# A change to a kernel

A Trainium2 kernel in raw Bass. Each change is traced through the code before it is run; then its result is given, and at the end why.

## The inputs

From the reference program:

~~~python
kernel_name = 'mk_conv_attn_hybrid_d2_conv_nchw256_r4_ddac19'
~~~

The reference program's inputs, by name, type and shape:

~~~text
x: float32 [4, 64, 56, 56]
L0_conv_w1c: float32 [32, 64]
L0_conv_b1c: float32 [32]
L0_conv_w2c: float32 [32, 64]
L0_conv_b2c: float32 [32]
L0_conv_w3c: float32 [64, 64]
L0_conv_b3c: float32 [64]
L0_conv_bn1_g: float32 [32]
L0_conv_bn1_b: float32 [32]
L0_conv_bn1_m: float32 [32]
L0_conv_bn1_v: float32 [32]
L0_conv_cw1: float32 [32, 32]
L0_conv_bn2_g: float32 [32]
L0_conv_bn2_b: float32 [32]
L0_conv_bn2_m: float32 [32]
L0_conv_bn2_v: float32 [32]
L0_conv_cw2: float32 [8, 32]
L0_conv_cw2_b: float32 [8]
L1_attn_att_w: float32 [192]
L1_attn_z_w: float32 [64, 128]
L1_attn_z_b: float32 [64]
L1_attn_r_w: float32 [64, 128]
L1_attn_r_b: float32 [64]
L1_attn_f_w: float32 [64, 128]
L1_attn_f_b: float32 [64]
L1_ffn_Wg: float32 [64, 8]
L1_ffn_bg: float32 [8]
L1_ffn_W1: float32 [8, 64, 256]
L1_ffn_b1: float32 [8, 256]
L1_ffn_W2: float32 [8, 256, 64]
L1_ffn_b2: float32 [8, 64]
~~~

## The kernel

This version passes the check below. Parts that the changes do not touch are left out, as marked.

~~~python
from contextlib import ExitStack
import numpy as np
import concourse.bass as bass
from concourse import mybir
F32 = mybir.dt.float32
F16 = mybir.dt.float16
ALU = mybir.AluOpType
ACT = mybir.ActivationFunctionType
AX = mybir.AxisListType
B, C, H, W = 4, 64, 56, 56
PIX = H * W
PAIRS = B // 2
# ... lines 13 to 15 left out
NH, SP = 8, 8
NQ = 4
ROWS = 8
CH = ROWS * W
NCH = H // ROWS
# ... lines 21 to 30 left out
    at, out = 0, {}
# ... lines 32 to 42 left out
def conv_prepare(nc, x, consts, tok_c, cst, tok, x1, x2p, x3st, x3_dram, x3_sent):
    with ExitStack() as ctx:
        def sb(name, shape, dt=F32):
            return ctx.enter_context(nc.sbuf_tensor(name, shape, dt))
        def sem(name):
            return ctx.enter_context(nc.semaphore(name))
# ... lines 49 to 54 left out
        var = sb("cp_var", [128, PAIRS])
# ... lines 56 to 60 left out
        psx = ctx.enter_context(nc.psum_tensor("cp_psx", [128, 2, 4, BANK], F32))
# ... lines 62 to 80 left out
        def mat(name, i=0, n=128):
            a = CONV_COLS[name][0] + i * n
            return cst[:, a:a + n]
# ... lines 84 to 106 left out
                def link(ins):
                    n[0] += 1
                    ins.then_inc(dve, 1)
                    v.wait_ge(dve, n[0])
# ... lines 111 to 200 left out
def conv_main(nc, x, cst, front, win, x3_dram, x3_sent, conv_out, tres_in, last_in, early_added):
    with ExitStack() as ctx:
# ... lines 203 to 206 left out
        def sem(name):
            return ctx.enter_context(nc.semaphore(name))
        QCH = CH // NQ
        EXT = QCH // 2
        ND, RING = 3, 18
        diff = sb("cm_diff", [128, ND, NQ, CH])
        hid = sb("cm_hid", [128, 2, B, CH])
        lg = sb("cm_lg", [128, RING, CH])
# ... lines 215 to 254 left out
        def mat(name, n=128):
            a = CONV_COLS[name][0]
            return cst[:, a:a + n]
# ... lines 258 to 521 left out
TT = 128
NT = -(-PIX // TT)
LAST = PIX - (NT - 1) * TT
GROUP = 4
NG = -(-NT // GROUP)
E, HID = 8, 256
HT = E * HID // 128
EP = E // 2
# ... lines 530 to 536 left out
TVEC = {n: i for i, n in enumerate(["keep", "one", "wa", "wb", "wc", "bz", "br", "bf"])}
# ... lines 538 to 541 left out
def columns_of(k):
    return slice(k * CH, (k + 1) * CH) if isinstance(k, int) else bass.ds(k * CH, CH)
def tile_tokens(n):
    return TT if n < NT - 1 else LAST
def group_tiles(g):
    return range(GROUP * g, min(NT, GROUP * (g + 1)))
def attention(nc, tok, tres, xa, xhat, xT, xs, vh, vl, wa, attn, early_added, last_in, t1_dram, in_t, rden_dram):
    with ExitStack() as ctx:
# ... lines 550 to 553 left out
        def sem(name):
            return ctx.enter_context(nc.semaphore(name))
# ... lines 556 to 561 left out
        DP, DN = 16, CH // 16
# ... lines 563 to 571 left out
        halves = sb("at_halves", [DP, 2, DN])
        den = sb("at_den", [DP, DN])
        var = sb("at_var", [128, PAIRS, 2 * NT])
# ... lines 575 to 577 left out
        sq = flat[:, 0:NT * 128].rearrange("p (n c) -> p n c", c=128)
        hi = [attn[:, B - PAIRS + t, :].bitcast(F16)[:, 0:PIX] for t in range(PAIRS)]
        lo = [attn[:, B - PAIRS + t, :].bitcast(F16)[:, PIX:2 * PIX] for t in range(PAIRS)]
# ... lines 581 to 593 left out
        var_done = sem("at_var_done")
# ... lines 595 to 598 left out
        back_out = sem("at_back_out")
        hi_done = sem("at_hi_done")
        ready = sem("at_ready")
        chain = sem("at_chain")
        split = sem("at_split")
# ... lines 604 to 617 left out
        exp_done = sem("at_exp_done")
        sum_done = sem("at_sum_done")
# ... lines 620 to 626 left out
        def mat(name, i=0, n=128):
            a = TOK_COLS[name][0] + i * n
            return tok[:, a:a + n]
# ... lines 630 to 646 left out
        def before(b, q, n):
# ... lines 648 to 650 left out
        def back_bank(t, g):
            if t == 0:
                return ps_a if g % 2 else ps_m[:, RB - 1, :]
            return ps_s[:, 1, g % 2, :]
        def sum_rows(m):
            return slice(64, 128) if m % 2 == 0 else slice(0, 64)
        def group_rows(g):
            return tile_tokens(group_tiles(g)[-1])
# ... lines 659 to 663 left out
        with nc.Block() as block:
            @block.sync
            def _(sp):
# ... lines 667 to 670 left out
                def stack(t):
                    sp.wait_ge(stored[t], 16)
                    sp.wait_ge(split, NG + t)
                    for i in range(2):
                        part = slice(64 * i, 64 * i + 64)
                        sp.dma_start(xs[0:64, 2 * t + i, :], hi[t][part, :]).then_inc(spread[2 * t + i], 16)
                        sp.dma_start(xs[64:128, 2 * t + i, :], lo[t][part, :]).then_inc(spread[2 * t + i], 16)
# ... lines 678 to 734 left out
            def _(pe):
# ... lines 736 to 811 left out
                def body(b, q, i, par):
# ... lines 813 to 858 left out
            def _(act):
# ... lines 860 to 863 left out
                def body(b, q, i, par):
# ... lines 865 to 890 left out
                def turn_out(t, g):
                    tiles = group_tiles(g)
                    w = group_rows(g)
                    here = slice(tiles[0], tiles[-1] + 1)
# ... lines 895 to 901 left out
                def turn_back_out(t, g):
                    at = group_columns(g)
                    bank = back_bank(t, g)[:, 0:at.stop - at.start]
                    act.wait_ge(back, t * NG + g + 1)
                    act.copy(xhat[:, t, at], bank).then_inc(back_out, 1)
                    if t == 0:
                        act.activation(hi[t][:, at], bank, ACT.Identity, bias=vec("one"),
                                       scale=vec("keep")).then_inc(hi_done, 1)
                def first_half(t):
                    act.wait_ge(back_out, (t + 1) * NG)
                    act.activation(hi[t], xhat[:, t, :], ACT.Identity, bias=vec("one"),
                                   scale=vec("keep")).then_inc(hi_done, 1)
# ... lines 914 to 923 left out
            def _(v):
                n = [0]
                def link(ins):
                    n[0] += 1
                    ins.then_inc(chain, 1)
                    v.wait_ge(chain, n[0])
# ... lines 930 to 936 left out
                def by_row(tile, g):
                    tiles = group_tiles(g)
                    return tile[0:group_rows(g), tiles[0]:tiles[-1] + 1, :].rearrange("p n (i c) -> p (n i) c", i=2)
                def add(t):
# ... lines 941 to 949 left out
                def normalize(t, g):
                    at = by_row(xT[:, t, :, :], g)
                    v.wait_ge(rstd_done, t * NG + g + 1)
                    v.tensor_tensor(at, at, rstd[0:group_rows(g), t, rows(g)].unsqueeze(2).broadcast_to(list(at.shape)),
                                    ALU.mult).then_inc(normed, 1)
                def lower(g):
                    at = group_columns(g)
                    v.wait_ge(hi_done, g + 1)
                    v.scalar_tensor_tensor(out=lo[0][:, at], in0=back_bank(0, g)[:, 0:at.stop - at.start],
                                           scalar=vec("keep"), in1=hi[0][:, at], op0=ALU.mult,
                                           op1=ALU.subtract).then_inc(split, 1)
                def second_half(t):
                    v.wait_ge(hi_done, NG + t)
                    v.scalar_tensor_tensor(out=lo[t], in0=xhat[:, t, :], scalar=vec("keep"), in1=hi[t],
                                           op0=ALU.mult, op1=ALU.subtract).then_inc(split, 1)
# ... lines 965 to 974 left out
                for i in range(2):
                    part = slice(64 * i, 64 * i + 64)
# ... lines 977 to 980 left out
                for i in range(2):
                    part = slice(64 * i, 64 * i + 64)
                    v.tensor_copy(proj[part, i, 63:64], vec("wa")[part])
# ... lines 984 to 998 left out
                def block_out(n, par):
                    v.wait_ge(sum_done, n * SL + SL)
                    v.wait_ge(divided, n + 1)
                    v.tensor_copy(stage[:, par, :], ps_a[:, 0:CH]).then_inc(sums_out, 1)
                def invert(n):
                    v.wait_ge(gathered, (n + 1) * 32)
                    v.tensor_tensor(den[:, :], halves[:, 0, :], halves[:, 1, :], ALU.add).then_inc(den_summed, 1)
                    v.wait_ge(den_summed, n + 1)
                    v.reciprocal(den[:, :], den[:, :]).then_inc(inverted, 1)
                def body(b, q, i, par):
                    step = (b, q) if isinstance(q, int) else None
                    for e in range(RO):
                        if b < B:
                            v.wait_ge(rough_done, i * RO + e + 1)
                            v.tensor_reduce(mpart[:, e // NCH, e % NCH:e % NCH + 1], ps_m[0:NORM, e % RB, 0:CH],
                                            AX.X, ALU.max).then_inc(rough_max, 1)
# ... lines 1015 to 1027 left out
                    if b < B:
                        v.wait_ge(rough_max, i * RO + RO)
                        v.tensor_reduce(mtop[:, :], mpart[:, :, :], AX.X, ALU.max).then_inc(top_done, 1)
# ... lines 1031 to 1040 left out
def gates_and_experts(nc, tok, ffn_c, wa, xhat, xT, attn, tres, in_t, t1_dram, out):
    with ExitStack() as ctx:
        def sb(name, shape, dt=F32):
            return ctx.enter_context(nc.sbuf_tensor(name, shape, dt))
        def sem(name):
            return ctx.enter_context(nc.semaphore(name))
        R = NT * 2
        NHB = 8
# ... lines 1049 to 1056 stand in the diff
        wt = sb("wt", [128, PAIRS, PIX], F16)
        hb = sb("ge_hb", [128, 2])
        var = sb("ge_var", [128, R])
        rstd = sb("ge_rstd", [128, R])
        mhalf = sb("ge_mhalf", [128, R])
        lg = sb("ge_lg", [128, R, E])
        eq = sb("ge_eq", [128, R, E])
        one1 = sb("ge_one1", [128, R, E])
        best = sb("ge_best", [128, 4, R])
        hid = sb("ge_hid", [128, NHB, CH])
        wide = sb("ge_wide", [128, CH])
        part = sb("ge_part", [128, EP, CH])
# ... lines 1069 to 1083 stand in the diff
            return hidden_banks(b, k)[j % len(hidden_banks(b, k))]
        def back_bank(t, g):
            return ps[:, 4] if t == 0 else ps_n[:, 0]
# ... lines 1087 to 1091 left out
        tanh_done = sem("ge_tanh_done")
        used = sem("ge_used")
        dve = sem("ge_dve")
        wt_zero = sem("ge_wt_zero")
# ... lines 1096 to 1099 left out
        var_done = sem("ge_var_done")
        rstd_done = sem("ge_rstd_done")
        normed = sem("ge_normed")
        back = sem("ge_back")
# ... lines 1104 to 1113 stand in the diff
        w_out = sem("ge_w_out")
        h_done = sem("ge_h_done")
# ... lines 1116 to 1119 left out
        part_done = sem("ge_part_done")
        sum_done = sem("ge_sum_done")
        total_done = sem("ge_total_done")
        res_done = sem("ge_res_done")
        sent = sem("ge_sent")
        def mat(name, i=0, n=128):
            cols, tile = (FFN_COLS, ffn) if name in FFN_COLS else (TOK_COLS, tok)
            a = cols[name][0] + i * n
            return tile[:, a:a + n]
        def vec(name):
            a = TOK_COLS["tvec"][0] + TVEC[name]
            return tok[:, a:a + 1]
        def group_rows(g):
# ... lines 1133 to 1147 stand in the diff
                        k = pair * 2 + i
                        body(b, k, b * NCH + k, (b, pair * 2 + i - 1))
        with nc.Block() as block:
            @block.sync
# ... lines 1152 to 1164 stand in the diff
                                 tres[64 * i:64 * i + 64, b // 2, columns_of(k)]).then_inc(sent, 16)
                units(sp, body)
                sp.wait_ge(sent, 16 * UNITS)
            @block.tensor
# ... lines 1169 to 1179 stand in the diff
                def gate_sums(n):
                    (t, k), j = divmod(n // 3, NCH), n % 3
                    pe.wait_ge(input_done, n + 1)
# ... lines 1183 to 1189 stand in the diff
                def turn(t, g):
                    at, n = tokens_of(g)
                    pe.wait_ge(used, t * NCH + min(NCH, -(-(at + n) // CH)))
# ... lines 1193 to 1199 stand in the diff
                                        tres[:, t, n * TT:n * TT + w], mat("centre"), start=True, stop=True)
# ... lines 1201 to 1207 stand in the diff
                        ins = pe.transpose(back_bank(t, g)[:, (n % GROUP) * TT:(n % GROUP) * TT + w],
                                           xT[0:w, t, n, :], mat("ident")[0:w, 0:w])
                    ins.then_inc(back, 1)
                def logits(t, g):
                    pe.wait_ge(back_out, t * NG + g + 1)
# ... lines 1213 to 1219 left out
                def turn_weights(t, g):
                    pe.wait_ge(w_done, t + 1)
                    if g >= 2:
                        pe.wait_ge(w_out, t * NG + g - 1)
                    for n in group_tiles(g):
                        w = tile_tokens(n)
                        ins = pe.transpose(ps_n[0:16, g % 2, n % GROUP * TT:n % GROUP * TT + w],
# ... lines 1227 to 1258 stand in the diff
                    ep = j // HP2
                    n, a, h = order(ep)[j % HP2]
                    if j % HP2 == 0 and (before or ep >= 2):
                        pe.wait_ge(part_done, u * EP + ep - 1)
                    pe.wait_ge(gelu_done, u * HT + j + 1)
                    ins = pe.matmul(ps_o[64 * a:64 * a + 64, ep % 2, 0:CH], mat("w2", n, C), hid[:, j % NHB, :],
                                    start=(h == 0), stop=(h == 1), tile_position=(0, 64 * a))
# ... lines 1266 to 1271 stand in the diff
                    pe.matmul(ps_w[:, 0:CH], spread16[:, s * 128:(s + 1) * 128], wt[:, b // 2, columns_of(k)],
                              start=True, stop=True).then_inc(wide_done, 1)
                def body(b, k, u, before):
# ... lines 1275 to 1281 stand in the diff
                        for h, w in enumerate((w1h, w1l)):
# ... lines 1283 to 1292 stand in the diff
                        for j in group:
                            hidden(j)
# ... lines 1295 to 1298 left out
                        for j in group:
                            if j >= HP2:
                                outer(j - HP2, u, before)
                            elif before:
                                outer(HT - HP2 + j, u - 1, True)
                        if HP2 + 2 in group and before:
# ... lines 1305 to 1311 stand in the diff
                    pe.matmul(ps_t[64 * i:64 * i + 64, 0:CH], mat("fold", 0, C), total[:, 1, :], start=True,
# ... lines 1313 to 1319 stand in the diff
                    outer(j, UNITS - 1, True)
                fold(B - 1, UNITS - 1)
            @block.scalar
            def _(act):
# ... lines 1324 to 1332 stand in the diff
                    tiles = group_tiles(g)
                    w = group_rows(g)
                    here = slice(tiles[0], tiles[-1] + 1)
# ... lines 1336 to 1387 stand in the diff
                    for j in range(HT):
                        n = order(j // HP2)[j % HP2][0]
                        act.wait_ge(h_done, u * HT + j + 1)
                        if before or j >= NHB:
                            act.wait_ge(o_done, u * EP + j // HP2 - 1)
# ... lines 1393 to 1400 stand in the diff
                n_dve = [0]
                def link(ins):
                    n_dve[0] += 1
                    ins.then_inc(dve, 1)
                    v.wait_ge(dve, n_dve[0])
# ... lines 1406 to 1412 stand in the diff
                    link(v.scalar_tensor_tensor(out=f, in0=f, scalar=1.0, in1=z, op0=ALU.add, op1=ALU.mult))
                    link(v.tensor_tensor(r, r, f, ALU.add))
                    v.scalar_tensor_tensor(out=tres[:, t, at], in0=r, scalar=0.5, in1=tres[:, t, at],
                                           op0=ALU.mult, op1=ALU.add).then_inc(used, 1)
                def by_row(tile, g):
                    tiles = group_tiles(g)
                    return tile[0:group_rows(g), tiles[0]:tiles[-1] + 1, :].rearrange("p n (i c) -> p (n i) c", i=2)
# ... lines 1420 to 1426 stand in the diff
                    at = by_row(xT[:, t, :, :], g)
# ... lines 1428 to 1436 stand in the diff
                        p = TT if a == 0 else LAST
                        bg = mat("bg", 0, 2 * E)[0:p].unsqueeze(1).broadcast_to([p, w - a, 2 * E])
                        ins = v.tensor_tensor(lg[0:p, 2 * a:2 * w, :].rearrange("p (n i) e -> p n (i e)", i=2),
                                              logit_bank(t)[0:p, 16 * a:16 * w].rearrange("p (n c) -> p n c", c=16),
                                              bg, ALU.add)
# ... lines 1442 to 1466 stand in the diff
                def weights_out(t, g):
                    at, n = tokens_of(g)
                    v.wait_ge(w_half, t * NG + g + 1)
                    v.tensor_tensor(wt[32:48, t, at:at + n], ps_n[0:16, g % 2, 0:n], wt[0:16, t, at:at + n],
                                    ALU.subtract).then_inc(w_out, 1)
# ... lines 1472 to 1517 stand in the diff
                        if before or ep >= 1:
                            v.wait_ge(part_done, u * EP + ep)
                        v.tensor_copy(wide[:, :], ps_w[:, 0:CH]).then_inc(wide_out, 1)
                        v.wait_ge(o_done, u * EP + ep + 1)
                        v.wait_ge(wide_out, u * EP + ep + 1)
                        if ep == 1 and before:
                            residual(*before, u - 1)
                        if before:
                            v.wait_ge(sum_done, u * 3)
# ... lines 1527 to 1534 stand in the diff
                    v.wait_ge(total_done, u + 1)
                    v.tensor_tensor(at, at, ps_t[64 * i:64 * i + 64, 0:CH], ALU.add).then_inc(res_done, 1)
# ... lines 1537 to 1539 left out
            def _(pool):
                def root(t, g):
                    w = group_rows(g)
# ... lines 1543 to 1578 stand in the diff
    tok = np.zeros((128, TOK_N), f)
# ... lines 1580 to 1582 left out
        at = cols[name][0] + i * a.shape[1]
# ... lines 1584 to 1621 left out
    v[:, TVEC["wa"]] = np.tile(a[:C], 2)
# ... lines 1623 to 1628 left out
def build(nc, x, conv_c, tok_c, ffn_c, out):
# ... lines 1630 to 1633 left out
    with ExitStack() as whole:
# ... lines 1635 to 1641 left out
        wa = sb("wa", [128, 3 * C])
# ... lines 1643 to 1655 left out
        xhat = second_window(win)
        with nc.sbuf_tensor("attn", [128, B, PIX], F32) as attn:
# ... lines 1658 to 1666 left out
        at = CONV_COLS[name][0] + i * a.shape[1]
# ... lines 1668 to 1723 left out
~~~

## The check

Each version is built for the chip and then run in the instruction-level simulator with its race detector on. The run must end, and the outputs must be finite and agree with the reference within bounds. A version can fail by a data race, a semaphore race, a deadlock, NaN or inf, wrong values, a read of memory that it has not written, or a refusal by the build. The simulator fills memory that was never written with NaN and refuses most reads of bytes that still belong to an earlier tile.

## Change 1, to the kernel above

~~~diff
--- before.py
+++ after.py
@@ -1049,8 +1049,11 @@
         NB = PAIRS * NCH
         UNITS = B * NCH
         HP2 = HT // EP
-        WIDE_AT = 5
-        TURN_D, BACK_D = 2, 5
+        HALF = 4 * GROUP * TT
+        EARLY, SECOND_AT, WIDE_AT = 2, 6, 12
+        PLAIN = NCH + EARLY
+        TURN_D, BACK_D = 3, 6
+        FRONT = NG + BACK_D + 1
         ffn = sb("ffn", [128, FFN_N])
         w1h = sb("w1h", [128, E * HID], F16)
         w1l = sb("w1l", [128, E * HID], F16)
@@ -1069,15 +1072,27 @@
         total = sb("ge_total", [128, 2, CH])
         spread16 = sb("ge_spread16", [128, 2 * EP * 128], F16)
         ps = ctx.enter_context(nc.psum_tensor("ge_ps", [128, 8, BANK], F32))
-        g3 = hid[:, 0:6, :].rearrange("p (g j) n -> p g j n", j=3)
         own = [attn[:, 2 * t:2 * t + 2, :].rearrange("p b n -> p (b n)") for t in range(PAIRS)]
-        sq = [own[t][:, 0:NT * 128].rearrange("p (n c) -> p n c", c=128) for t in range(PAIRS)]
+        spent = own[0][:, PIX:PIX + 6 * CH].rearrange("p (j n) -> p j n", n=CH)
+        sq = [own[t][:, 0:(NT - 1) * 128].rearrange("p (n c) -> p n c", c=128) for t in range(PAIRS)]
         own16 = [own[t].bitcast(F16).rearrange("p (b n) -> p b n", b=4) for t in range(PAIRS)]
         hi = [own16[t][:, 2, :] for t in range(PAIRS)]
         lo = [own16[t][:, 3, :] for t in range(PAIRS)]
         ps_o, ps_w, ps_t, ps_n = ps[:, 2:4], ps[:, 4], ps[:, 5], ps[:, 6:8]
         def narrow(b, k):
-            return b == 0 and k < WIDE_AT
+            return b < 2 and b * NCH + k < WIDE_AT
+        def gate_tile(t, k, j):
+            if t == 0:
+                return hid[:, 3 * (k % 2) + j, :]
+            if k == 0:
+                return part[:, j, :]
+            if k == 1:
+                return total[:, j - 1, :] if j else part[:, EP - 1, :]
+            return spent[:, 3 * (k % 2) + j, :]
+        def gate_bank(n):
+            return ps[:, n % 4] if n < 3 * PLAIN else ps_n[:, n % 2]
+        def cut(p):
+            return slice(0, HALF) if p == 0 else slice(HALF, PIX)
         def hidden_banks(b, k):
             return (0, 1) if narrow(b, k) else (0, 1, 6, 7)
         def hidden_bank(b, k, j):
@@ -1104,10 +1119,10 @@
         back_out = sem("ge_back_out")
         hi_done = sem("ge_hi_done")
         split = sem("ge_split")
-        stacked = [sem(f"ge_stacked{t}") for t in range(PAIRS)]
+        stacked = [[sem(f"ge_stacked{t}{p}") for p in range(2)] for t in range(PAIRS)]
         logits_done = sem("ge_logits_done")
         diff_done = sem("ge_diff_done")
-        exp_done = sem("ge_exp_done")
+        share_done = sem("ge_share_done")
         w_done = sem("ge_w_done")
         w_turned = sem("ge_w_turned")
         w_half = sem("ge_w_half")
@@ -1133,15 +1148,18 @@
             return tile_tokens(group_tiles(g)[-1])
         def rows_of(g):
             return slice(2 * GROUP * g, min(R, 2 * GROUP * (g + 1)))
+        def squares(t, g):
+            at = group_tiles(g)[0] if g < NG - 1 else 0
+            return sq[t][0:group_rows(g), at:at + len(group_tiles(g)), :]
         def tokens_of(g):
             tiles = group_tiles(g)
             return tiles[0] * TT, sum(tile_tokens(n) for n in tiles)
         def order(ep):
             return [((2 * ep + a) * 2 + h, a, h) for h in range(2) for a in range(2)]
         def units(eng, body):
-            for k in range(NCH):
-                body(0, k, k, (0, k - 1) if k else None)
-            for b in range(1, B):
+            for u in range(2 * NCH):
+                body(*divmod(u, NCH), u, divmod(u - 1, NCH) if u else None)
+            for b in range(2, B):
                 body(b, 0, b * NCH, (b - 1, NCH - 1))
                 with eng.Fori(0, NCH // 2) as pair:
                     for i in (1, 2):
@@ -1152,13 +1170,19 @@
             def _(sp):
                 sp.dma_start(ffn[:, :], ffn_c).then_inc(ffn_in, 16)
                 sp.dma_start(tres[:, 1, :], t1_dram[1]).then_inc(in_t[1], 16)
-                for t in range(PAIRS):
-                    sp.wait_ge(split, t + 1)
+                def stack(t, p):
+                    sp.wait_ge(split, t * NG + (4 if p == 0 else NG))
+                    at = cut(p)
                     for i in range(2):
                         part_i = slice(64 * i, 64 * i + 64)
-                        sp.dma_start(own16[t][0:64, i, :], hi[t][part_i, :]).then_inc(stacked[t], 16)
-                        sp.dma_start(own16[t][64:128, i, :], lo[t][part_i, :]).then_inc(stacked[t], 16)
+                        sp.dma_start(own16[t][0:64, i, at], hi[t][part_i, at]).then_inc(stacked[t][p], 16)
+                        sp.dma_start(own16[t][64:128, i, at], lo[t][part_i, at]).then_inc(stacked[t][p], 16)
+                for p in range(2):
+                    stack(0, p)
                 def body(b, k, u, before):
+                    if (b, k) == (1, NCH - 1):
+                        for p in range(2):
+                            stack(1, p)
                     sp.wait_ge(res_done, u + 1)
                     i = b % 2
                     sp.dma_start(bass.AP(tensor=out.tensor, offset=b * C * PIX + k * CH, ap=[[PIX, C], [1, CH]]),
@@ -1169,11 +1193,15 @@
             def _(pe):
                 def gate_input(n):
                     (t, k), j = divmod(n // 3, NCH), n % 3
-                    if n >= 4:
+                    if n >= 3 * PLAIN + 2:
+                        pe.wait_ge(tanh_done, n - 1)
+                    elif n == 3 * PLAIN:
+                        pe.wait_ge(w_out, NG)
+                    elif n >= 4 and n < 3 * PLAIN:
                         pe.wait_ge(tanh_done, n - 3)
                     for i in range(2):
                         part = slice(64 * i, 64 * i + 64)
-                        ins = pe.matmul(ps[part, n % 4, 0:CH], mat("wx", 2 * j + i, C)[part, :],
+                        ins = pe.matmul(gate_bank(n)[part, 0:CH], mat("wx", 2 * j + i, C)[part, :],
                                         xhat[part, t, columns_of(k)], start=True, stop=False,
                                         tile_position=(64 * i, 64 * i))
                     ins.then_inc(input_done, 1)
@@ -1183,7 +1211,7 @@
                     for i in range(2):
                         part = slice(64 * i, 64 * i + 64)
                         other = slice(64 - 64 * i, 128 - 64 * i)
-                        ins = pe.matmul(ps[part, n % 4, 0:CH], wa[other, j * C:(j + 1) * C],
+                        ins = pe.matmul(gate_bank(n)[part, 0:CH], wa[other, j * C:(j + 1) * C],
                                         attn[other, 2 * t + 1, columns_of(k)], start=False, stop=True,
                                         tile_position=(64 - 64 * i, 64 * i))
                     ins.then_inc(gate_done, 1)
@@ -1193,7 +1221,7 @@
                     if g >= 2:
                         pe.wait_ge(turned_out, t * NG + g - 1)
                     elif t > 0:
-                        pe.wait_ge(w_out, t * NG)
+                        pe.wait_ge(tanh_done, 3 * NB)
                     for n in group_tiles(g):
                         w = tile_tokens(n)
                         ins = pe.matmul(ps_n[0:w, g % 2, (n % GROUP) * 128:(n % GROUP) * 128 + 128],
@@ -1201,7 +1229,9 @@
                     ins.then_inc(turned, 1)
                 def turn_back(t, g):
                     pe.wait_ge(normed, t * NG + g + 1)
-                    if g >= 1:
+                    if g >= 1 and t == 0:
+                        pe.wait_ge(split, g)
+                    elif g >= 1:
                         pe.wait_ge(back_out, t * NG + g)
                     for n in group_tiles(g):
                         w = tile_tokens(n)
@@ -1227,32 +1257,41 @@
                                            lg[0:w, 2 * n:2 * n + 2, :].rearrange("p r e -> p (r e)"),
                                            mat("ident")[0:w, 0:w])
                     ins.then_inc(w_turned, 1)
-                for i in range(NB):
-                    for n in range(3 * i, 3 * i + 3):
-                        gate_input(n)
-                        if n >= 1:
-                            gate_sums(n - 1)
-                    if i == NB - 1:
-                        gate_sums(3 * NB - 1)
+                for i in range(FRONT):
+                    if i < PLAIN:
+                        for n in range(3 * i, 3 * i + 3):
+                            gate_input(n)
+                            if n > 3 * i:
+                                gate_sums(n - 1)
+                        gate_sums(3 * i + 2)
                     if 0 <= i - TURN_D < NG:
                         turn(0, i - TURN_D)
                     if 0 <= i - BACK_D < NG:
                         turn_back(0, i - BACK_D)
                     if i == BACK_D + 1:
                         pe.wait_ge(ffn_in, 16)
-                    if 0 <= i - BACK_D - 1 < NG:
+                    if i > BACK_D:
                         logits(0, i - BACK_D - 1)
-                for g in range(NG):
-                    turn_weights(0, g)
-                def aside(k, j):
-                    if k == 0 and j % 2 == 0 and j // 2 < NG:
+                def aside(u, j):
+                    for at, groups in (((0, 0), (0, 1)), ((0, 2), (2, 3)), ((0, 6), (4, 5)), ((0, 10), (6,))):
+                        if (u, j) == at:
+                            for g in groups:
+                                turn_weights(0, g)
+                    if 1 <= u <= NCH - EARLY and j in (0, 4, 8, 12):
+                        n = 3 * (PLAIN + u - 1) + j // 4
+                        if j < 12:
+                            gate_input(n)
+                        if j > 0:
+                            gate_sums(n - 1)
+                    if u == SECOND_AT and j % 2 == 0 and j // 2 < NG:
                         turn(1, j // 2)
-                    if k == 2 and j % 2 == 0 and j // 2 < NG:
+                    if u == SECOND_AT + 2 and j % 2 == 0 and j // 2 < NG:
                         turn_back(1, j // 2)
-                    if k == 2 and j % 2 == 1 and j >= 3:
+                    if u == SECOND_AT + 2 and j % 2 == 1 and j >= 3:
                         logits(1, (j - 3) // 2)
-                    for at, groups in (((3, 14), (0, 1)), ((4, 2), (2, 3)), ((4, 6), (4, 5)), ((4, 10), (6,))):
-                        if (k, j) == at:
+                    for at, groups in (((SECOND_AT + 4, 6), (0, 1)), ((SECOND_AT + 4, 10), (2, 3)),
+                                       ((SECOND_AT + 4, 14), (4, 5)), ((SECOND_AT + 5, 2), (6,))):
+                        if (u, j) == at:
                             for g in groups:
                                 turn_weights(1, g)
                 def outer(j, u, before):
@@ -1266,6 +1305,8 @@
                     if j % HP2 == HP2 - 1:
                         ins.then_inc(o_done, 1)
                 def weights(b, k, u, ep):
+                    if b == 0 and ep == 0:
+                        pe.wait_ge(w_out, min(NG, (columns_of(k).stop - 1) // (GROUP * TT) + 1))
                     if ep >= 1 or not (isinstance(u, int) and u == 0):
                         pe.wait_ge(wide_out, u * EP + ep)
                     s = (b % 2) * EP + ep
@@ -1275,7 +1316,7 @@
                     def hidden(j):
                         n = order(j // HP2)[j % HP2][0]
                         behind = len(hidden_banks(b, k))
-                        if b == 0 and k == WIDE_AT and j < 4:
+                        if isinstance(u, int) and u == WIDE_AT and j < 4:
                             behind = 2
                         if before or j >= behind:
                             pe.wait_ge(gelu_done, u * HT + j - behind + 1)
@@ -1283,10 +1324,13 @@
                             ins = pe.matmul(ps[:, hidden_bank(b, k, j), 0:CH], w[:, n * 128:(n + 1) * 128],
                                             own16[b // 2][:, b % 2, columns_of(k)], start=(h == 0), stop=(h == 1))
                         ins.then_inc(h_done, 1)
-                    if b % 2 == 0 and isinstance(k, int) and k == 0:
-                        pe.wait_ge(stacked[b // 2], 64)
-                    if b == 0 and k in (0, WIDE_AT):
-                        pe.wait_ge(w_out, NG if k == 0 else 2 * NG)
+                    if b == 0 and k in (0, 4):
+                        pe.wait_ge(stacked[0][k // 4], 64)
+                    if b == 2 and isinstance(k, int):
+                        pe.wait_ge(stacked[1][0], 64)
+                        pe.wait_ge(stacked[1][1], 64)
+                    if isinstance(u, int) and u == WIDE_AT:
+                        pe.wait_ge(w_out, 2 * NG)
                     size = 2 if narrow(b, k) else HP2
                     for first in range(0, HT, size):
                         group = range(first, first + size)
@@ -1305,7 +1349,7 @@
                             fold(before[0], u - 1)
                         if narrow(b, k):
                             for j in group:
-                                aside(k, j)
+                                aside(u, j)
                 def fold(b, u):
                     i = b % 2
                     pe.wait_ge(sum_done, u * 3 + 3)
@@ -1313,7 +1357,7 @@
                               stop=True, tile_position=(0, 64 * i)).then_inc(total_done, 1)
                 pe.wait_ge(cast, 2)
                 pe.wait_ge(w1l_done, 1)
-                pe.wait_ge(tanh_done, 3 * NB)
+                pe.wait_ge(tanh_done, 3 * PLAIN)
                 units(pe, body)
                 weights(B - 1, NCH - 1, UNITS - 1, EP - 1)
                 for j in range(HT - HP2, HT):
@@ -1324,9 +1368,12 @@
                 def tanh(t, k, j):
                     g = t * NCH + k
                     act.wait_ge(gate_done, 3 * g + j + 1)
-                    if j == 0 and g >= 2:
+                    if j == 0 and (2 <= g < NCH or k >= EARLY + 2):
                         act.wait_ge(used, g - 1)
-                    act.activation(g3[:, g % 2, j, :], ps[:, (3 * g + j) % 4, 0:CH], ACT.Tanh,
+                    elif j == 0 and t == 1 and k == EARLY:
+                        act.wait_ge(stacked[0][0], 64)
+                        act.wait_ge(stacked[0][1], 64)
+                    act.activation(gate_tile(t, k, j), gate_bank(3 * g + j)[:, 0:CH], ACT.Tanh,
                                    bias=vec("bz") if j == 0 else hb[:, j - 1:j],
                                    scale=1.0 if j == 0 else 0.5).then_inc(tanh_done, 1)
                 def turn_out(t, g):
@@ -1336,52 +1383,55 @@
                     bank = ps_n[0:w, g % 2, 0:128 * len(tiles)]
                     act.wait_ge(turned, t * NG + g + 1)
                     act.copy(xT[0:w, t, here, :].rearrange("p n c -> p (n c)"), bank)
-                    act.activation(sq[t][0:w, here, :].rearrange("p n c -> p (n c)"), bank,
+                    if g == NG - 1:
+                        act.wait_ge(var_done, t * NG + 1)
+                    act.activation(squares(t, g).rearrange("p n c -> p (n c)"), bank,
                                    ACT.Square).then_inc(turned_out, 1)
                 def turn_back_out(t, g):
                     at, n = tokens_of(g)
                     act.wait_ge(back, t * NG + g + 1)
                     act.copy(xhat[:, t, at:at + n], back_bank(t, g)[:, 0:n]).then_inc(back_out, 1)
-                def first_half(t):
-                    act.wait_ge(back_out, (t + 1) * NG)
-                    act.copy(hi[t], xhat[:, t, :]).then_inc(hi_done, 1)
-                def weight_exp(t):
+                    if t == 0:
+                        act.copy(hi[t][:, at:at + n], back_bank(t, g)[:, 0:n]).then_inc(hi_done, 1)
+                def share(t):
                     act.wait_ge(diff_done, t + 1)
-                    act.activation(best[:, 2, :], best[:, 1, :], ACT.Exp).then_inc(exp_done, 1)
+                    act.activation(best[:, 2, :], best[:, 1, :], ACT.Tanh, scale=0.5).then_inc(share_done, 1)
                 def weights_half(t, g):
                     at, n = tokens_of(g)
                     act.wait_ge(w_turned, t * NG + g + 1)
                     act.copy(wt[0:16, t, at:at + n], ps_n[0:16, g % 2, 0:n]).then_inc(w_half, 1)
                 act.wait_ge(dve, 1)
-                for i in range(NB):
-                    for j in range(3):
-                        tanh(*divmod(i, NCH), j)
+                for i in range(FRONT):
+                    if i < PLAIN:
+                        for j in range(3):
+                            tanh(*divmod(i, NCH), j)
                     if 0 <= i - TURN_D < NG:
                         turn_out(0, i - TURN_D)
                     if 0 <= i - BACK_D < NG:
                         turn_back_out(0, i - BACK_D)
-                    if i == 3:
+                    if i == 4:
                         act.wait_ge(ffn_in, 16)
                         act.copy(w1h[:, :], mat("w1", 0, E * HID)).then_inc(cast, 1)
-                    if i == 4:
+                    if i == 5:
                         act.copy(spread16[:, :], mat("spread", 0, 2 * EP * 128)).then_inc(cast, 1)
-                    if i == BACK_D + NG:
-                        first_half(0)
-                weight_exp(0)
+                share(0)
                 act.wait_ge(wt_zero, 2)
-                for g in range(NG):
-                    weights_half(0, g)
-                def aside(k, j):
-                    if k == 0 and j % 2 == 1 and j // 2 < NG:
+                def aside(u, j):
+                    for at, groups in (((0, 1), (0, 1)), ((0, 3), (2, 3)), ((0, 7), (4, 5)), ((0, 11), (6,))):
+                        if (u, j) == at:
+                            for g in groups:
+                                weights_half(0, g)
+                    if 1 <= u <= NCH - EARLY and j in (5, 9, 13):
+                        tanh(1, EARLY + u - 1, (j - 5) // 4)
+                    if u == SECOND_AT and j % 2 == 1 and j // 2 < NG:
                         turn_out(1, j // 2)
-                    if k == 2 and j % 2 == 1 and j // 2 < NG:
+                    if u == SECOND_AT + 2 and j % 2 == 1 and j // 2 < NG:
                         turn_back_out(1, j // 2)
-                    if (k, j) == (3, 1):
-                        first_half(1)
-                    if (k, j) == (3, 11):
-                        weight_exp(1)
-                    for at, groups in (((3, 15), (0, 1)), ((4, 3), (2, 3)), ((4, 7), (4, 5)), ((4, 11), (6,))):
-                        if (k, j) == at:
+                    if (u, j) == (SECOND_AT + 4, 5):
+                        share(1)
+                    for at, groups in (((SECOND_AT + 4, 7), (0, 1)), ((SECOND_AT + 4, 11), (2, 3)),
+                                       ((SECOND_AT + 4, 15), (4, 5)), ((SECOND_AT + 5, 3), (6,))):
+                        if (u, j) == at:
                             for g in groups:
                                 weights_half(1, g)
                 def body(b, k, u, before):
@@ -1393,8 +1443,8 @@
                         act.activation(hid[:, j % NHB, :], ps[:, hidden_bank(b, k, j), 0:CH], ACT.Gelu,
                                        bias=mat("b1", n, 1)).then_inc(gelu_done, 1)
                         if narrow(b, k):
-                            aside(k, j)
-                act.wait_ge(used, NB)
+                            aside(u, j)
+                act.wait_ge(used, NCH)
                 units(act, body)
             @block.vector
             def _(v):
@@ -1406,7 +1456,7 @@
                 def residual_of_gates(t, k):
                     g = t * NCH + k
                     at = columns_of(k)
-                    z, r, f = (g3[:, g % 2, j, :] for j in range(3))
+                    z, r, f = (gate_tile(t, k, j) for j in range(3))
                     v.wait_ge(in_t[t], 16)
                     v.wait_ge(tanh_done, 3 * (g + 1))
                     v.scalar_tensor_tensor(out=r, in0=r, scalar=1.0, in1=xhat[:, t, at], op0=ALU.add, op1=ALU.mult)
@@ -1420,7 +1470,8 @@
                 def variance(t, g):
                     w = group_rows(g)
                     v.wait_ge(turned_out, t * NG + g + 1)
-                    link(v.tensor_reduce(var[0:w, rows_of(g)], by_row(sq[t], g), AX.X, ALU.add))
+                    link(v.tensor_reduce(var[0:w, rows_of(g)],
+                                         squares(t, g).rearrange("p n (i c) -> p (n i) c", i=2), AX.X, ALU.add))
                     v.tensor_scalar(var[0:w, rows_of(g)], var[0:w, rows_of(g)], 1.0 / C, EPS, ALU.mult,
                                     ALU.add).then_inc(var_done, 1)
                 def normalize(t, g):
@@ -1428,9 +1479,11 @@
                     v.wait_ge(rstd_done, t * NG + g + 1)
                     v.tensor_tensor(at, at, rstd[0:group_rows(g), rows_of(g)].unsqueeze(2).broadcast_to(list(at.shape)),
                                     ALU.mult).then_inc(normed, 1)
-                def second_half(t):
-                    v.wait_ge(hi_done, t + 1)
-                    v.tensor_tensor(lo[t], xhat[:, t, :], hi[t], ALU.subtract).then_inc(split, 1)
+                def lower(g):
+                    at, n = tokens_of(g)
+                    v.wait_ge(hi_done, g + 1)
+                    v.tensor_tensor(lo[0][:, at:at + n], back_bank(0, g)[:, 0:n], hi[0][:, at:at + n],
+                                    ALU.subtract).then_inc(split, 1)
                 def biased(t):
                     v.wait_ge(logits_done, (t + 1) * NG)
                     for a, w in ((0, NT - 1), (NT - 1, NT)):
@@ -1442,25 +1495,24 @@
                     link(ins)
                 def wide_best(i):
                     return best[:, i, :].unsqueeze(2).broadcast_to([128, R, E])
-                def largest(i, out):
+                def largest(i):
+                    link(v.tensor_reduce(best[:, i, :], lg[:, :, :], AX.X, ALU.max))
+                def ranked(i):
                     rank = mat("rank", 0, E).unsqueeze(1).broadcast_to([128, R, E])
-                    link(v.tensor_reduce(best[:, i, :], lg[:, :, :], AX.X, ALU.max))
                     link(v.tensor_tensor(eq[:, :, :], lg[:, :, :], wide_best(i), ALU.is_equal))
                     link(v.tensor_tensor(eq[:, :, :], eq[:, :, :], rank, ALU.mult))
                     link(v.tensor_reduce(best[:, 3, :], eq[:, :, :], AX.X, ALU.max))
-                    link(v.tensor_tensor(out, eq[:, :, :], wide_best(3), ALU.is_equal))
                 def first_expert():
-                    largest(0, one1[:, :, :])
+                    link(v.tensor_tensor(one1[:, :, :], eq[:, :, :], wide_best(3), ALU.is_equal))
                     link(v.scalar_tensor_tensor(out=lg[:, :, :], in0=one1[:, :, :], scalar=-3.0e38, in1=lg[:, :, :],
                                                 op0=ALU.mult, op1=ALU.add))
                 def second_expert():
-                    largest(1, eq[:, :, :])
+                    link(v.tensor_tensor(eq[:, :, :], eq[:, :, :], wide_best(3), ALU.is_equal))
                     v.tensor_tensor(best[:, 1, :], best[:, 1, :], best[:, 0, :], ALU.subtract).then_inc(diff_done, 1)
                 def weights(t):
-                    v.wait_ge(exp_done, t + 1)
-                    link(v.tensor_scalar(best[:, 3, :], best[:, 2, :], 1.0, None, ALU.add))
-                    link(v.reciprocal(best[:, 0, :], best[:, 3, :]))
-                    link(v.tensor_tensor(best[:, 1, :], best[:, 2, :], best[:, 0, :], ALU.mult))
+                    v.wait_ge(share_done, t + 1)
+                    v.tensor_scalar(best[:, 0, :], best[:, 2, :], -0.5, 0.5, ALU.mult, ALU.add)
+                    link(v.tensor_scalar(best[:, 1, :], best[:, 2, :], 0.5, 0.5, ALU.mult, ALU.add))
                     v.tensor_tensor(one1[:, :, :], one1[:, :, :], wide_best(0), ALU.mult)
                     link(v.tensor_tensor(eq[:, :, :], eq[:, :, :], wide_best(1), ALU.mult))
                     v.tensor_tensor(lg[:, :, :], one1[:, :, :], eq[:, :, :], ALU.add).then_inc(w_done, 1)
@@ -1472,46 +1524,65 @@
                 a = TOK_COLS["tvec"][0] + TVEC["br"]
                 link(v.tensor_scalar(hb[:, :], tok[:, a:a + 2], 0.5, None, ALU.mult))
                 v.memset(lg[:, :, :], 0.0)
-                for i in range(NB):
-                    residual_of_gates(*divmod(i, NCH))
+                for i in range(FRONT):
+                    if i > BACK_D:
+                        lower(i - BACK_D - 1)
+                    if i < NCH:
+                        residual_of_gates(0, i)
                     if 0 <= i - TURN_D < NG:
                         variance(0, i - TURN_D)
                     if 0 <= i - TURN_D - 1 < NG:
                         normalize(0, i - TURN_D - 1)
-                    if i == 5:
+                    if i == BACK_D + 1:
                         v.wait_ge(cast, 1)
                         v.tensor_tensor(w1l[:, :], mat("w1", 0, E * HID), w1h[:, :], ALU.subtract).then_inc(w1l_done, 1)
-                    if i == BACK_D + NG:
-                        biased(0)
-                        first_expert()
+                biased(0)
+                largest(0)
+                ranked(0)
+                first_expert()
+                largest(1)
+                ranked(1)
                 second_expert()
                 weights(0)
                 v.wait_ge(wt_zero, 2)
-                for g in range(NG):
-                    weights_out(0, g)
-                def aside(k, ep):
-                    for at, groups in (((0, 1), (0, 1)), ((0, 2), (2, 3)), ((0, 3), (4, 5)), ((1, 0), (6,))):
-                        if (k, ep) == at:
+                residual_of_gates(1, 0)
+                weights_out(0, 0)
+                weights_out(0, 1)
+                residual_of_gates(1, 1)
+                def aside(u, ep):
+                    for at, groups in (((0, 0), (2, 3)), ((0, 1), (4, 5)), ((0, 2), (6,))):
+                        if (u, ep) == at:
+                            for g in groups:
+                                weights_out(0, g)
+                    if 2 <= u <= NCH - EARLY + 1 and ep == 0:
+                        residual_of_gates(1, EARLY + u - 2)
+                    n = SECOND_AT
+                    for at, groups in (((n, 1), (0, 1)), ((n, 2), (2, 3)), ((n, 3), (4, 5)), ((n + 1, 0), (6,))):
+                        if (u, ep) == at:
                             for g in groups:
                                 variance(1, g)
-                    for at, groups in (((1, 0), (0, 1)), ((1, 1), (2, 3)), ((1, 2), (4, 5)), ((1, 3), (6,))):
-                        if (k, ep) == at:
+                    for at, groups in (((n + 1, 0), (0, 1)), ((n + 1, 1), (2, 3)), ((n + 1, 2), (4, 5)), ((n + 1, 3), (6,))):
+                        if (u, ep) == at:
                             for g in groups:
                                 normalize(1, g)
-                    if (k, ep) == (2, 3):
+                    if (u, ep) == (n + 2, 3):
                         biased(1)
-                    if (k, ep) == (3, 0):
+                        largest(0)
+                    if (u, ep) == (n + 3, 0):
+                        ranked(0)
+                    if (u, ep) == (n + 3, 1):
                         first_expert()
-                    if (k, ep) == (3, 1):
+                        largest(1)
+                    if (u, ep) == (n + 3, 2):
+                        ranked(1)
+                    if (u, ep) == (n + 3, 3):
                         second_expert()
-                    if (k, ep) == (3, 2):
+                    if (u, ep) == (n + 4, 0):
                         weights(1)
-                    for at, groups in (((3, 3), (0, 1)), ((4, 0), (2, 3)), ((4, 1), (4, 5)), ((4, 2), (6,))):
-                        if (k, ep) == at:
+                    for at, groups in (((n + 4, 1), (0, 1)), ((n + 4, 2), (2, 3)), ((n + 4, 3), (4, 5)), ((n + 5, 0), (6,))):
+                        if (u, ep) == at:
                             for g in groups:
                                 weights_out(1, g)
-                    if (k, ep) == (5, 0):
-                        second_half(1)
                 def body(b, k, u, before):
                     for ep in range(EP):
                         v.wait_ge(wide_done, u * EP + ep + 1)
@@ -1527,8 +1598,8 @@
                         v.scalar_tensor_tensor(out=part[:, ep, :], in0=ps_o[:, ep % 2, 0:CH], scalar=mat("b2", ep, 1),
                                                in1=wide[:, :], op0=ALU.add,
                                                op1=ALU.mult).then_inc(part_done, 1)
-                        if b == 0:
-                            aside(k, ep)
+                        if narrow(b, k):
+                            aside(u, ep)
                 def residual(b, k, u):
                     i = b % 2
                     at = tres[64 * i:64 * i + 64, b // 2, columns_of(k)]
@@ -1543,36 +1614,39 @@
                     pool.wait_ge(var_done, t * NG + g + 1)
                     pool.tensor_tensor(rstd[0:w, rows_of(g)], var[0:w, rows_of(g)], mhalf[0:w, rows_of(g)],
                                        ALU.pow).then_inc(rstd_done, 1)
+                def halves(g):
+                    at, n = tokens_of(g)
+                    pool.wait_ge(back_out, NG + g + 1)
+                    pool.tensor_copy(hi[1][:, at:at + n], xhat[:, 1, at:at + n]).then_inc(hi_done, 1)
+                    pool.wait_ge(hi_done, NG + g + 1)
+                    pool.tensor_tensor(lo[1][:, at:at + n], xhat[:, 1, at:at + n], hi[1][:, at:at + n],
+                                       ALU.subtract).then_inc(split, 1)
+                def aside(u, n):
+                    if u == SECOND_AT:
+                        root(1, 2 * n)
+                        root(1, 2 * n + 1)
+                    if (u, n) == (SECOND_AT + 1, 0):
+                        root(1, NG - 1)
+                    if SECOND_AT + 3 <= u and 3 * (u - SECOND_AT - 3) + n < NG:
+                        halves(3 * (u - SECOND_AT - 3) + n)
+                pool.wait_ge(dve, 1)
                 pool.memset(mhalf[:, :], -0.5).then_inc(wt_zero, 1)
-                pool.wait_ge(wt_zero, 1)
+                pool.memset(wt[:, :, :].rearrange("p t n -> p (t n)").bitcast(F32), 0.0).then_inc(wt_zero, 1)
+                pool.wait_ge(wt_zero, 2)
                 for g in range(NG):
                     root(0, g)
-                pool.memset(wt[:, :, :], 0.0).then_inc(wt_zero, 1)
-                pool.wait_ge(wt_zero, 2)
-                pool.wait_ge(hi_done, 1)
-                pool.tensor_tensor(lo[0], xhat[:, 0, :], hi[0], ALU.subtract).then_inc(split, 1)
                 def body(b, k, u, before):
-                    if b == 0 and k == 1:
-                        root(1, NG - 1)
-                    pool.wait_ge(part_done, u * EP + 2)
-                    pool.tensor_tensor(total[:, 0, :], part[:, 0, :], part[:, 1, :], ALU.add).then_inc(sum_done, 1)
-                    if b == 0 and k == 0:
-                        root(1, 0)
-                        root(1, 1)
-                    pool.wait_ge(part_done, u * EP + 3)
-                    pool.wait_ge(sum_done, u * 3 + 1)
-                    pool.tensor_tensor(total[:, 0, :], total[:, 0, :], part[:, 2, :], ALU.add).then_inc(sum_done, 1)
-                    if b == 0 and k == 0:
-                        root(1, 2)
-                        root(1, 3)
-                    pool.wait_ge(part_done, u * EP + 4)
-                    pool.wait_ge(sum_done, u * 3 + 2)
-                    if before:
-                        pool.wait_ge(total_done, u)
-                    pool.tensor_tensor(total[:, 1, :], total[:, 0, :], part[:, 3, :], ALU.add).then_inc(sum_done, 1)
-                    if b == 0 and k == 0:
-                        root(1, 4)
-                        root(1, 5)
+                    for n in range(3):
+                        pool.wait_ge(part_done, u * EP + n + 2)
+                        if n == 2 and before:
+                            pool.wait_ge(total_done, u)
+                        if n > 0:
+                            pool.wait_ge(sum_done, u * 3 + n)
+                        out = total[:, n // 2, :]
+                        pool.tensor_tensor(out, part[:, 0, :] if n == 0 else total[:, 0, :], part[:, n + 1, :],
+                                           ALU.add).then_inc(sum_done, 1)
+                        if narrow(b, k):
+                            aside(u, n)
                 units(pool, body)
 def token_constants(w):
     f = np.float32
~~~

### Trace

1. The diff, in order.
- Constants: HALF = 2048, EARLY = 2, SECOND_AT = 6, WIDE_AT = 12, PLAIN = 9, TURN_D/BACK_D = 3/6, FRONT = 14.
- Buffers: `g3` is replaced by `gate_tile` over `hid`, `part`, `total` and `spent` (attn[:,1]). `sq` loses one tile. `gate_bank` and `cut` are new, and `narrow` now spans two images.
- Semaphores: `stacked` is split per half; `exp_done` becomes `share_done`.
- `squares`, and `units` unrolled for u = 0..13.
- SP: `stack(t, p)`; the second pair is issued at (1,6).
- PE: gates for pair 1 from chunk 2 on move into units 1..5 on banks 6/7, with new waits in `turn`, `turn_back`, `weights` and `body`.
- ACT: `hi[0]` comes straight from bank 4; tanh replaces exp; `aside` goes by u.
- DVE: `lower`, and the ranking is cut into pieces.
- Pool: `halves`, `aside`, and memsets first.

2. Front gate banks. `gate_input(n)` for n = 0..26 uses banks n%4 and waits `tanh_done >= n - 3`, so gate n-4 is finished. The last sum runs inside its own trip (`gate_sums(3 * i + 2)`). `pe.wait_ge(tanh_done, 3 * PLAIN)` = 27 frees banks 0..3 before the units use 0,1 and `ps_o`.

3. Front gate tiles. Pair 0 alternates the halves of hid[0..5], guarded by `used >= g - 1`. Chunk (1,0) uses part[0..2]; (1,1) uses part[3], total[0], total[1], none of which the units have touched yet. Could unit 0 overwrite them early? `residual_of_gates(1, 1)` precedes the DVE units, which write `part` later, and its `link` waits cover the reads of `part`; Pool writes `total` only after `part_done`. `hid` is protected by `act.wait_ge(used, NCH)`.

4. Is attn[:,1] still needed when `hi[0]` is written there? Pair 0 `gate_sums(20)` is at PE i = 6, before `turn_back(0,0)` in the same trip. The Trainium skill states that matmuls complete in program order, so `back >= 1` orders the write after every gate read. xhat columns 0..511 are rewritten only after `turn(0,0)` waited for used >= 2; group 6 waits for 7.

5. Bank 4. ACT reads it twice and increments `hi_done`; `lower(g)` reads it after `hi_done >= g+1`; `turn_back(0,g)` waits `split >= g`. No two engines meet there, which matters because the skill says same-bank accesses by two engines collide. Cycle check: DVE i=7 lower(0) needs PE i=6, which needs normed 1 from DVE i=4. PE i=7 needs split 1 from DVE i=7. A middle trip: DVE i=9 lower(2) needs PE i=8, which needs split 2 from DVE i=8. The last trip, i=13, has the same shape. Unit 0's `ps_w` write follows `w_out >= 1`, which is after lower(6) on DVE.

6. `sq` with 24 tiles. Group 6 reuses slot 0; `act.wait_ge(var_done, t * NG + 1)` proves that group 0's reduce has finished. For pair 1, 24*128 = 3072 columns stay inside attn[:,2], so attn[:,3], still read by gates, is untouched. Deadlock? ACT (6,13) needs DVE (6,1), which needs o_done +2, given at PE j = 11. It does not close a cycle.

7. The stack DMAs write attn[:,0], over `sq[0]`. Split 4 comes at DVE i = 10; the linked variance(0,6) is at i = 9. Columns 0..2047 cover groups 0..3. PE chunk 3 ends at 1792; chunk 4 waits for `stacked[0][1]`. Each semaphore gets four DMAs of 16 and its waits ask for the full 64.

8. `spent` overlays hi[0]/lo[0]; 6*448 = 2688 columns fit in 3136. `tanh(1,2,0)` waits for both `stacked[0]` at 64, so the DMA reads are over; chunk 3 follows on ACT. Chunks 4..6 wait `used >= g - 1`: for chunk 4, used 10 comes from residual (1,2) at DVE u=2, while the ACT wait is at u=3.

9. Late gates. n=27 waits `w_out >= 7`, given at DVE (0,2) after o_done 3 (outer 11, at j = 15 of unit 0), while PE is at (1,0). n=28 uses the other ps_n bank and has no wait of its own; it follows n=27's wait. n=29 at (1,8) waits tanh_done 28, from ACT (1,5), whose gate_sums(27) was at PE (1,4). The last is gate_sums(41) at (5,12), with tanh at (5,13). `turn(1,0)` waits 42 and takes ps_n.

10. Weight turns, pair 0. PE (0,0) turns groups 0,1; ACT (0,1) halves them; DVE finishes them before its units. PE (0,6) group 5 needs w_out 4 from DVE (0,0), which needs o_done 1 = outer(3), issued in group (6,7) before the aside. PE (0,10) needs 5 from DVE (0,1): outer(7) is in group (10,11). The placement of the `weights` call is left out; it is not guessed at. `weights` asks 1 for chunk 0 (447//512+1) and 7 for chunk 6, matching the columns read.

11. Pair 1 normalisation. PE (6,10) needs used 14 from DVE (6,0), whose o_done comes at j = 7. Pool's roots at u = 6 follow DVE eps 1..3, and root 6 follows variance at (7,0). normalize(1,6) at (7,3) finishes once outer 15 runs in unit 8; turn_back(1,6) is at (8,12). Logits j = 3..15 follow ACT's odd slots.

12. Pair 1 weights. diff_done 2 is DVE (9,3), needing o_done 40 at PE u=10, j=3. ACT (10,5) shares; its gelu 5 precedes that, so PE hidden(7) proceeds. DVE (10,0) weights need o_done 41, issued before the PE (10,6) aside. PE (10,14) needs 11 from DVE (10,2): outer(11) is in group (14,15). PE (11,2) needs 12 from DVE (10,3): outer 15 is in group (2,3) of u=11. All precede their asides, and u=12 waits 14 before taking banks 6,7.

13. Could `split` or `hi_done`, raised by two engines, be met by the wrong one? Pool's first `halves` waits back_out 8, behind normed 8, which DVE issues after lower(6); DVE is strict FIFO. So the first seven increments of each always come first. `halves` writes attn[:,3] after all pair 1 gate reads for the same reason. It covers g = 0..2 at u=9, 3..5 at u=10, 6 at u=11. SP waits 11 and 14 at (1,6), and PE waits for both halves at b = 2. Its operands are all SBUF, legal for Pool.

14. Values. tanh(d/2) gives 0.5+0.5t = sigmoid(d) for the second expert and 0.5-0.5t for the first, equal to the old exp form. The unlinked write of best[0] precedes a linked op on the same FIFO, whose wait covers it. The split ranking keeps eq, best[3] and one1 in the old order. The `wt` memset as F32 covers 6272/2 words, and `wt_zero >= 2` guards its users.

15. Weighing. No fault was found. The riskiest access is ACT's tanh into `spent` over the split halves, closed by the two `stacked[0]` waits; next is the tight w_out chain at (10,14) and (11,2), closed by the outer matmuls preceding the aside. The remaining doubt is the omitted lines. The forecast is that the version passes.

Verdict before the run: it passes the check (chance of passing: 82 in 100).

### Result

The version passed the check. It also gave the right result on a Trainium2 chip.

## Why change 1 passed

A near version failed with a semaphore race:

~~~text
SemaphoreRace: SP (I-14663) increments semaphore 211:ge_stacked0 from 64 to 80 and is not ordered after PE (I-15072)'s wait for it >= 64, which can be met by SP (I-14658) (incremented it to 16), SP (I-14659) (incremented it to 32), SP (I-14660) (incremented it to 48), SP (I-14661) (incremented it to 64) and also by SP (I-14659) (incremented it to 32), SP (I-14660) (incremented it to 48), SP (I-14661) (incremented it to 64) and this update: on hardware the wait may pass after either.
~~~

From that version to this one:

~~~diff
--- before.py
+++ after.py
@@ -1120,5 +1120,5 @@
         hi_done = sem("ge_hi_done")
         split = sem("ge_split")
-        stacked = [sem(f"ge_stacked{t}") for t in range(PAIRS)]
+        stacked = [[sem(f"ge_stacked{t}{p}") for p in range(2)] for t in range(PAIRS)]
         logits_done = sem("ge_logits_done")
         diff_done = sem("ge_diff_done")
@@ -1176,6 +1176,6 @@
                     for i in range(2):
                         part_i = slice(64 * i, 64 * i + 64)
-                        sp.dma_start(own16[t][0:64, i, at], hi[t][part_i, at]).then_inc(stacked[t], 16)
-                        sp.dma_start(own16[t][64:128, i, at], lo[t][part_i, at]).then_inc(stacked[t], 16)
+                        sp.dma_start(own16[t][0:64, i, at], hi[t][part_i, at]).then_inc(stacked[t][p], 16)
+                        sp.dma_start(own16[t][64:128, i, at], lo[t][part_i, at]).then_inc(stacked[t][p], 16)
                 for p in range(2):
                     stack(0, p)
@@ -1326,7 +1326,8 @@
                         ins.then_inc(h_done, 1)
                     if b == 0 and k in (0, 4):
-                        pe.wait_ge(stacked[0], 64 if k == 0 else 128)
+                        pe.wait_ge(stacked[0][k // 4], 64)
                     if b == 2 and isinstance(k, int):
-                        pe.wait_ge(stacked[1], 128)
+                        pe.wait_ge(stacked[1][0], 64)
+                        pe.wait_ge(stacked[1][1], 64)
                     if isinstance(u, int) and u == WIDE_AT:
                         pe.wait_ge(w_out, 2 * NG)
@@ -1371,5 +1372,6 @@
                         act.wait_ge(used, g - 1)
                     elif j == 0 and t == 1 and k == EARLY:
-                        act.wait_ge(stacked[0], 128)
+                        act.wait_ge(stacked[0][0], 64)
+                        act.wait_ge(stacked[0][1], 64)
                     act.activation(gate_tile(t, k, j), gate_bank(3 * g + j)[:, 0:CH], ACT.Tanh,
                                    bias=vec("bz") if j == 0 else hb[:, j - 1:j],
~~~

The place where this version could most easily have broken is the half-by-half copy into the stacked operand. `stack(0, 0)` and `stack(0, 1)` each issue four DMAs of 16. SP waits only on `split` between them, so both sets can be in flight together.

In the near version all eight raised one `stacked[0]`, up to 128, while PE waited for 64 before chunk 0. The message shows the fault: the wait for >= 64 can be met by I-14658 to I-14661, or by I-14659 to I-14661 plus I-14663, which carries the semaphore from 64 to 80. I-14663 is the fifth of these increments and so the first second-half DMA, because SP issues the four of `stack(0, 0)` before those of `stack(0, 1)`. The wait could then pass with one first-half copy unfinished, and PE could read stale columns. That effect on a chip was not run.

Here `stacked[t][p]` gives each half its own semaphore. Its total is exactly 64, so `pe.wait_ge(stacked[0][k // 4], 64)` needs all four of that half. The two waits before chunk (1,2)'s tanh, and the two at `b == 2`, cover both halves.

The deciding rule comes from the message (different increments can meet one wait) and agrees with the Trainium skill's DMA page: in-flight DMAs that share a semaphore can satisfy a wait early, and their completion is not FIFO.

The trace in hindsight. The forecast was right. Step 7 decided it: "Each semaphore gets four DMAs of 16 and its waits ask for the full 64" is the property that the near version lacked, where eight DMAs shared one semaphore. Step 8 added the two waits before the tanh into `spent`. One remark in step 6 is false, without effect on the forecast: attn[:,3] is no longer "still read by gates" when `sq[1]` is written. `turn(1, 0)` waits for `tanh_done` 42, so all the pair 1 gate reads are over by then, as step 13 itself relies on. Step 10 leaves the placement of the `weights` call open, because those lines are left out. The pass shows that the build and the simulator met no deadlock there, and the chip run gave the right result.

To carry over. When a change splits one batch of DMAs into parts that are waited for separately, check that each part has its own semaphore and that every wait asks for that semaphore's full total, or that the later part's increments are ordered after the wait for the earlier part or after the increments which that wait counts; otherwise an intermediate count on a shared semaphore can be met by the other part's DMAs.
